# A change to a kernel

A Trainium2 kernel in raw Bass for eight cores. Each change is traced through the code before it is run; then its result is given, and at the end why.

## The inputs

From the reference program:

~~~python
kernel_name = 'mk_lm_tower_d1_tok_ids512_r4_b547d7'
~~~

The reference program's inputs, by name, type and shape, before any split over the cores:

~~~text
x: int32 [32, 512]
L0_tok_emb_weight: float32 [125, 128]
L0_tok_conv_weight: float32 [128, 1, 2]
L0_attn_attention_weights: float32 [128, 128]
L0_ffn_Ins_tk: float32 [1, 16, 128]
L0_ffn_gate_w: float32 [128, 8]
L0_ffn_expert_w: float32 [8, 128, 128]
L0_ffn_expert_b: float32 [8, 128]
L0_ffn_gamma_w: float32 [8, 128]
L0_ffn_beta_w: float32 [8, 128, 128]
L0_ffn_rmod_w: float32 [128, 8]
~~~

## The kernel

This version passes the check below. Parts that the changes do not touch are left out, as marked.

~~~python
import concourse.bass as bass
from concourse import mybir
from contextlib import ExitStack
def tower_kernel(
    nc: bass.Bass,
    tokens: bass.AP,
    emb_weight: bass.AP,
    conv_weight: bass.AP,
    attn_weight: bass.AP,
    instructions: bass.AP,
    gate_weight: bass.AP,
    expert_weight: bass.AP,
# ... lines 13 to 17 left out
):
    fp32 = mybir.dt.float32
    fp16 = mybir.dt.float16
    i32 = mybir.dt.int32
    ALU = mybir.AluOpType
    ACT = mybir.ActivationFunctionType
    AX = mybir.AxisListType
    B, S = tokens.shape
    V, D = emb_weight.shape
    E = gate_weight.shape[1]
    NI = instructions.shape[1]
    P = 128
    J = S // P
    HE = E // 2
# ... lines 32 to 37 stand in the diff
    EXPONENT_BITS = 0x7F800000
    PROJ_SCALE = 2.0 ** -14
    MASKED = -1e30
    H1_STEPS = 2 * QMAX * QMAX
    ATTENDED_MAX = 12.0
    out_rows = out.rearrange("b (p j) d -> b p j d", j=J)
    ctx = ExitStack()
    with ctx:
        def sb(name, shape, dt):
            return ctx.enter_context(nc.sbuf_tensor(name, shape, dt))
        def sem(name):
# ... lines 49 to 58 stand in the diff
        attn_hi = sb("attn_hi", [P, D], fp16)
        attn_lo = sb("attn_lo", [P, D], fp16)
        gate_w = sb("gate_w", [P, E], fp32)
        gate_hi = sb("gate_hi", [P, E], fp16)
        gate_lo = sb("gate_lo", [P, E], fp16)
        expert_w = sb("expert_w", [P, E, D], fp32)
# ... lines 65 to 67 left out
        expert_b = sb("expert_b", [E, D], fp32)
        beta_w = sb("beta_w", [P, E, D], fp32)
        gamma_w = sb("gamma_w", [E, D], fp32)
        gamma_t = sb("gamma_t", [P, E], fp32)
        rmod_w = sb("rmod_w", [P, E], fp32)
        ins_w = sb("ins_w", [NI, D], fp32)
        ins_mean = sb("ins_mean", [P, P], fp32)
        mean_of = sb("mean_of", [P, E, P], fp32)
        column_of = sb("column_of", [P, E, P], fp32)
        own_column = sb("own_column", [E, P], fp32)
        gam_of = sb("gam_of", [E, P], fp32)
        sixteenth = sb("sixteenth", [NI, P], fp32)
        router_gamma = sb("router_gamma", [P, E], fp32)
        gam = sb("gam", [P, E], fp32)
# ... lines 82 to 88 left out
        bias_blocks = sb("bias_blocks", [P, J, D], fp16)
# ... lines 90 to 102 stand in the diff
        inv_step = sb("inv_step", [P, 5], fp32)
        unscale = sb("unscale", [P, 5], fp32)
        h_scale = sb("h_scale", [P, 1], fp32)
        vocab_id = sb("vocab_id", [P, 1], fp32)
        first_wins = sb("first_wins", [P, J, E], fp32)
        minus_half = sb("minus_half", [P, J], fp32)
# ... lines 109 to 115 stand in the diff
        warm = sb("warm", [P, 256], fp16)
# ... lines 117 to 124 stand in the diff
        shift1 = sets("shift1_", [P, J], fp32)
# ... lines 126 to 129 left out
        uT_hi = sets("uT_hi", [P, S], fp16)
        uT_lo = sets("uT_lo", [P, S], fp16)
        pT_hi = sets("pT_hi", [P, S], fp16)
        pT_lo = sets("pT_lo", [P, S], fp16)
# ... lines 134 to 177 left out
        ps_s = [bank(f"ps_s{n}") for n in range(2)]
        ps_y = [bank(f"ps_y{n}") for n in range(2)]
        ps_o = [bank(f"ps_o{n}") for n in range(2)]
        ps_a = bank("ps_a")
# ... lines 182 to 190 stand in the diff
        tokens_made = sem("tokens_made")
# ... lines 192 to 199 stand in the diff
        bias_max_mm = sem("bias_max_mm")
        means_mm = sem("means_mm")
        means_out = sem("means_out")
        mean_masked = sem("mean_masked")
        gam_ready = sem("gam_ready")
        scales_ready = sem("scales_ready")
        centre_made = sem("centre_made")
        gate_mm = sem("gate_mm")
# ... lines 208 to 217 stand in the diff
        experts_ready = sem("experts_ready")
# ... lines 219 to 221 left out
        onehot_ready = sem("onehot_ready")
        h_mm = sem("h_mm")
        h_relu = sem("h_relu")
# ... lines 225 to 231 left out
        uthi_done = sem("uthi_done")
        utlo_done = sem("utlo_done")
        p_mm = sem("p_mm")
        phi_done = sem("phi_done")
        plo_done = sem("plo_done")
# ... lines 237 to 273 left out
        def y_slot(b, j):
# ... lines 275 to 278 left out
            if i % 2:
                return ps_s, (i - 2 if i - 2 > first else None)
            return ps_y, (i - 2 if i - 2 >= first else first - 1)
# ... lines 282 to 297 stand in the diff
                sp.dma_start(out_rows[b, :, :, :], out_sb[b][:, :, :]).then_inc(out_stored, 16)
            for half in range(2):
                js = slice(half * J // 2, (half + 1) * J // 2)
                sp.wait_ge(finished[B - 1], (half + 1) * J // 2)
                sp.dma_start(out_rows[B - 1, :, js, :], out_sb[B - 1][:, js, :]).then_inc(out_stored, 16)
            sp.wait_ge(out_stored, 16 * (B + 1))
        @block.tensor
        def _(pe):
# ... lines 306 to 348 stand in the diff
            def bias_products():
                pe.wait_ge(mean_masked, 1)
                pe.wait_ge(loaded["beta"], 16)
                pe.wait_ge(loaded["bias"], 16)
                pe.wait_ge(expert_hi_done, 2)
                for e in range(E):
                    nc.tensor.matmul(ps_y[0][:, 0:D], mean_of[:, e, :], beta_w[:, e, :], start=(e == 0), stop=False)
# ... lines 356 to 372 stand in the diff
                    for j in range(J):
                        for tap in range(2):
                            toks = onehot[b][0:V, tap + j:tap + j + J * (P - 1) + 1:J]
                            last = nc.tensor.matmul(ps_embed[b][:, j * D:(j + 1) * D], toks,
                                                    (table_hi, table_lo)[part][0:V, tap, :],
                                                    start=(part == 0 and j == 0 and tap == 0),
                                                    stop=(part == 1 and j == J - 1 and tap == 1))
# ... lines 380 to 386 stand in the diff
                    pe.wait_ge(u1_done[b], j + 1)
                    last = nc.tensor.transpose(ps_a[:, j * P:(j + 1) * P], u1[b][:, j, 0:D], ident[:, :])
                last.then_inc(t_mm, 1)
# ... lines 390 to 409 stand in the diff
            def attend(b, s):
# ... lines 411 to 417 stand in the diff
                for t in range(J):
                    last = nc.tensor.matmul(o, probs[b % 2][:, t, s * P:(s + 1) * P], u1[b][:, t, 0:D + 1],
                                            start=(t == 0), stop=(t == J - 1))
                last.then_inc(o_mm, 1)
# ... lines 422 to 428 stand in the diff
                        pe.wait_ge(plo_done, B)
                pe.wait_ge(h2_done, b * 2 + half + 1)
                for j in range(half * J // 2, (half + 1) * J // 2):
                    last = nc.tensor.transpose(ps_ffn[b][:, j * P:(j + 1) * P], h2[b][:, j, :], ident[:, :])
                last.then_inc(h2_mm, 1)
            def gate(b):
                if b == 0:
                    pe.wait_ge(gate_ready, 1)
# ... lines 437 to 454 left out
            def experts(b, j, half):
# ... lines 456 to 469 left out
                for n, (h, w) in enumerate(((h2T_hi, expert_hi), (h2T_hi, expert_lo), (h2T_lo, expert_hi))):
                    last = nc.tensor.matmul(banks[half][:, :], h[b][:, rows], w[:, es, :],
# ... lines 472 to 516 stand in the diff
            experts(0, 0, 0)
# ... lines 518 to 585 left out
            experts(3, 2, 0)
# ... lines 587 to 605 stand in the diff
                act.wait_ge(means_mm, 2)
                nc.scalar.activation(gamma_t[:, :], ps_y[1][:, 0:E], ACT.Copy).then_inc(means_out, 1)
            def experts_hi(half):
                act.wait_ge(scales_ready, 1)
                act.wait_ge(expert_mm, half + 1)
                es = slice(half * HE, (half + 1) * HE)
                centred = ps_y[half][:, :].rearrange("p (e d) -> p e d", e=HE)
                nc.scalar.activation(expert_hi[:, es, :], centred, ACT.Copy, scale=inv_step[:, 2:3])
                nc.scalar.activation(expert_lifted[:, es, :], centred, ACT.Copy, scale=inv_step[:, 2:3])\
                  .then_inc(expert_hi_done, 1)
            def relu(b):
# ... lines 617 to 627 stand in the diff
                                         bias=shift1[b][:, j:j + 1], scale=rstd1[b][:, j:j + 1]).then_inc(u1_done[b], 1)
            def u1_hi(b):
                act.wait_ge(t_mm, b + 1)
                nc.scalar.activation(uT_hi[b][:, :], ps_a[:, :], ACT.Copy, scale=LIFT).then_inc(uthi_done, 1)
            def p_hi(b):
                act.wait_ge(p_mm, b + 1)
                nc.scalar.activation(pT_hi[b][:, :], ps_a[:, :], ACT.Copy, scale=PROJ_SCALE).then_inc(phi_done, 1)
# ... lines 635 to 657 left out
            def y_out(b, j):
# ... lines 659 to 664 left out
                for n in range(HE):
                    y = y_slot(b, j)[0][1][:, n * D:(n + 1) * D]
# ... lines 667 to 694 stand in the diff
# ... lines 695 to 740 left out
        def _(dve):
            count = [0]
            def link(ins):
                count[0] += 1
                ins.then_inc(dve_setup, 1)
                dve.wait_ge(dve_setup, count[0])
            def powers(cols):
# ... lines 748 to 833 stand in the diff
                dve.wait_ge(gam_ready, 1)
                nc.vector.tensor_scalar(gam_y[:, :], gam[:, :], unscale[:, 2:3], None, ALU.mult)\
                  .then_inc(gam_y_ready, 1)
            def measure_bias():
                dve.wait_ge(bias_mm, 1)
# ... lines 839 to 865 stand in the diff
# ... lines 866 to 869 left out
                last.then_inc(mv1_done, 1)
# ... lines 871 to 879 left out
            def u1_lo(b):
                dve.wait_ge(uthi_done, b + 1)
                nc.vector.scalar_tensor_tensor(uT_lo[b][:, :], ps_a[:, :], LIFT, uT_hi[b][:, :],
                                               ALU.mult, ALU.subtract).then_inc(utlo_done, 1)
# ... lines 884 to 963 left out
            def combine_weights(b, n):
# ... lines 965 to 969 left out
                elif n == 2:
                    dve.wait_ge(prob_step, (b + 1) * PROB)
                    ins = nc.vector.tensor_tensor(combine_y[b][:, :, :], picks[b][:, :, :], prob_y[b][:, :, :],
                                                  ALU.mult)
                elif n == 3:
                    ins = nc.vector.tensor_tensor(
# ... lines 976 to 978 left out
                elif n == 4:
                    ins = nc.vector.tensor_tensor(combine[b][:, :, :], picks[b][:, :, :], prob_lift[b][:, :, :],
                                                  ALU.mult)
                else:
                    ins = nc.vector.tensor_tensor(cpack[b][:, :, E:2 * E], combine[b][:, :, :], cpack[b][:, :, 0:E],
# ... lines 984 to 999 left out
            def finish(b, j, tiles):
# ... lines 1001 to 1005 left out
                nc.vector.tensor_tensor(out_sb[b][:, js, :], acc[b][:, js, :],
# ... lines 1007 to 1038 stand in the diff
            stats_1(3)
            aggregate_1(3)
# ... lines 1041 to 1058 stand in the diff
            routing(0, 3)
# ... lines 1060 to 1235 left out
        def _(pool):
            count = [0]
            def link(ins):
                count[0] += 1
# ... lines 1240 to 1255 stand in the diff
                nc.gpsimd.memset(lift[:, :], LIFT)
# ... lines 1257 to 1262 left out
                nc.gpsimd.affine_select(out=own_column[:, :], in_=own_column[:, :], compare_op=ALU.not_equal,
# ... lines 1264 to 1271 stand in the diff
                    nc.gpsimd.memset(cpack[b][:, :, :], 0.0)
# ... lines 1273 to 1299 left out
            def rstd_1(b):
                pool.wait_ge(mv1_done, b + 1)
                nc.gpsimd.tensor_tensor(var1[b][:, :], mv1[b][:, :, 1], eps[:, :], ALU.add).then_inc(var1_done, 1)
                pool.wait_ge(var1_done, b + 1)
                nc.gpsimd.tensor_tensor(rstd1[b][:, :], var1[b][:, :], minus_half[:, :], ALU.pow)\
                  .then_inc(rstd1_done, 1)
# ... lines 1306 to 1349 left out
            def finish_on_pool(b, j, tiles):
# ... lines 1351 to 1355 left out
                nc.gpsimd.tensor_tensor(out_sb[b][:, js, :], acc[b][:, js, :],
                                        odd_sum[i // 2 % 4][:, j % 2:j % 2 + tiles, :], ALU.add)\
                  .then_inc(finished[b], tiles)
            make_consts()
            rstd_1(0)
            mask_means()
            experts_lo(0)
            rstd_1(1)
            experts_lo(1)
            rstd_1(2)
            rstd_1(3)
            split_bias()
            rstd_2(0)
            probabilities(0)
            rstd_2(1)
# ... lines 1371 to 1395 left out
    tokens = _np.ascontiguousarray(inputs['x'])
# ... lines 1397 to 1411 left out
~~~

## The check

Each version is built for the chip and then run in the instruction-level simulator with its race detector on. The run must end, and the outputs must be finite and agree with the reference within bounds. A version can fail by a data race, a semaphore race, a deadlock, NaN or inf, wrong values, a read of memory that it has not written, or a refusal by the build. The simulator fills memory that was never written with NaN and refuses most reads of bytes that still belong to an earlier tile. The race detector takes semaphore waits and drains, with what follows from them, as order. Queue order serves between TensorE's matmuls and transposes, except in the row-tile case below; on another engine it does not order a compute instruction's write after an earlier compute instruction's read, whatever the distance. It also counts as data races, when nothing orders them, two engines on one PSUM bank and 32-partition quadrant, reads included; two matmuls from different row tiles of one tiling mode into one bank and quadrant; and two Pool instructions in which different Q7 cores both read or both write the same 16 partitions, the cores being counted from each operand's start partition. A wait on an engine's compute instruction covers its earlier compute instructions. Most reads of SBUF or PSUM bytes last written under another tensor's name are refused, padding included.

## Change 1, to the kernel above

~~~diff
--- before.py
+++ after.py
@@ -32,6 +32,7 @@
     EPS = 1e-5
     QMAX = 127.0
     ROUND = 12582912.0
+    COARSE = 16.0
     LIFT = 1024.0
     H_LIFT = 2.0 ** 14
     TINY = 1e-30
@@ -49,10 +50,11 @@
             return ctx.enter_context(nc.semaphore(name))
         emb = sb("emb", [P, D], fp32)
         emb_q = sb("emb_q", [P, D], fp32)
-        conv = sb("conv", [P, D * 2], fp32)
-        conv_q = sb("conv_q", [P, D * 2], fp32)
-        taps = sb("taps", [P, 2, D], fp32)
-        table = sb("table", [P, 2, D], fp32)
+        conv = sb("conv", [P, 2], fp32)
+        taps_round = sb("taps_round", [P, 2], fp32)
+        taps_coarse = sb("taps_coarse", [P, 2], fp32)
+        taps_hi = sb("taps_hi", [P, 2], fp16)
+        taps_lo = sb("taps_lo", [P, 2], fp16)
         table_hi = sb("table_hi", [P, 2, D], fp16)
         table_lo = sb("table_lo", [P, 2, D], fp16)
         attn_w = sb("attn_w", [P, D], fp32)
@@ -90,13 +92,12 @@
         lo_rows = sb("lo_rows", [P, J, 16], fp32)
         minus_lo = sb("minus_lo", [P, 1], fp32)
         emb_max = sb("emb_max", [P, 1], fp32)
-        emb_top = sb("emb_top", [1, 1], fp32)
         conv_max = sb("conv_max", [P, 1], fp32)
         weight_max = sb("weight_max", [P, 3], fp32)
-        weight_top = sb("weight_top", [3, 1], fp32)
-        weight_diag = sb("weight_diag", [3, 3], fp32)
+        weight_top = sb("weight_top", [P, 3], fp32)
         bias_max = sb("bias_max", [P, 1], fp32)
-        bias_top = sb("bias_top", [1, 1], fp32)
+        bias_top = sb("bias_top", [P, 1], fp32)
+        quant_top = sb("quant_top", [P, 2], fp32)
         quant_step = sb("quant_step", [P, 2], fp32)
         quant_inv = sb("quant_inv", [P, 2], fp32)
         step_of = sb("step_of", [P, 5], fp32)
@@ -109,7 +110,6 @@
         idle = sb("idle", [P, 2 * B], fp32)
         eps = sb("eps", [P, J], fp32)
         lift = sb("lift", [P, J], fp32)
-        ones = sb("ones", [4, P], fp32)
         ident = sb("ident", [P, P], fp32)
         centre = sb("centre", [P, P], fp32)
         ident16 = sb("ident16", [P, P], fp16)
@@ -117,8 +117,8 @@
         tables_in = sb("tables_in", [P, 1], fp16)
         def sets(name, shape, dt, n=B):
             return [sb(f"{name}{i}", shape, dt) for i in range(n)]
-        y_first = sb("y_first", [P, S], i32)
-        y_rest = sb("y_rest", [P, (B - 1) * S], i32)
+        y = sb("y", [B, S], i32)
+        y_row = sb("y_row", [B, S], fp16)
         onehot = sets("onehot", [P, S + 1], fp16)
         h1 = sets("h1_", [P, J, D], fp32)
         u1 = sets("u1_", [P, J, D + 4], fp32)
@@ -182,9 +182,12 @@
         ps_b = bank("ps_b")
         O_STEP = 256
         ps_embed = [ps_a, ps_o[0], ps_o[1], ps_b]
+        ps_tokens = [ps_y[0], ps_y[1], ps_y[0], ps_y[1]]
+        ps_top = ps_s[0]
+        ps_taps = ps_s[1]
         ps_ffn = [ps_b] * (B - 1) + [ps_a]
         loaded = {n: sem(f"loaded_{n}") for n in ("emb", "conv", "attn", "gate", "expert", "bias", "beta", "small")}
-        y_loaded = [sem(f"y_loaded{n}") for n in range(2)]
+        y_loaded = sem("y_loaded")
         out_stored = sem("out_stored")
         warm_made = sem("warm_made")
         ident_made = sem("ident_made")
@@ -192,8 +195,18 @@
         consts_made = sem("consts_made")
         pool_setup = sem("pool_setup")
         dve_setup = sem("dve_setup")
+        ident16_made = sem("ident16_made")
+        sixteenth_made = sem("sixteenth_made")
+        rows_made = sem("rows_made")
+        rows_mm = sem("rows_mm")
+        conv_max_found = sem("conv_max_found")
+        conv_max_mm = sem("conv_max_mm")
         emb_max_found = sem("emb_max_found")
         emb_max_mm = sem("emb_max_mm")
+        attn_max_found = sem("attn_max_found")
+        attn_max_mm = sem("attn_max_mm")
+        attn_scaled = sem("attn_scaled")
+        attn_hi_done = sem("attn_hi_done")
         weight_max_found = sem("weight_max_found")
         weight_max_mm = sem("weight_max_mm")
         bias_max_found = sem("bias_max_found")
@@ -208,10 +221,8 @@
         expert_mm = sem("expert_mm")
         expert_hi_done = sem("expert_hi_done")
         bias_mm = sem("bias_mm")
-        taps_measured = sem("taps_measured")
-        taps_rounded = sem("taps_rounded")
-        emb_ready = sem("emb_ready")
-        taps_ready = sem("taps_ready")
+        taps_split = sem("taps_split")
+        taps_mm = sem("taps_mm")
         table_ready = sem("table_ready")
         attn_ready = sem("attn_ready")
         gate_ready = sem("gate_ready")
@@ -282,16 +293,10 @@
         block = ctx.enter_context(nc.Block())
         @block.sync
         def _(sp):
-            sp.dma_start(emb[0:V, :], emb_weight).then_inc(loaded["emb"], 16)
-            sp.dma_start(y_first[:, :], tokens[0, :].partition_broadcast(P)).then_inc(y_loaded[0], 16)
+            sp.dma_start(emb[0:112, :], emb_weight[0:112, :]).then_inc(loaded["emb"], 16)
+            sp.dma_start(emb[112:V, :], emb_weight[112:V, :]).then_inc(loaded["emb"], 16)
             sp.dma_start(attn_w[:, :], attn_weight).then_inc(loaded["attn"], 16)
             sp.dma_start(expert_w[:, :, :], expert_weight.rearrange("e l d -> l e d")).then_inc(loaded["expert"], 16)
-            sp.dma_start(y_rest[:, :], tokens[1:B, :].rearrange("b s -> (b s)").partition_broadcast(P))\
-              .then_inc(y_loaded[1], 16)
-            sp.dma_start(ins_w[:, :], instructions[0, :, :]).then_inc(loaded["small"], 16)
-            sp.dma_start(gamma_w[:, :], gamma_weight).then_inc(loaded["small"], 16)
-            sp.dma_start(rmod_w[:, :], rmod_weight).then_inc(loaded["small"], 16)
-            sp.dma_start(expert_b[:, :], expert_bias).then_inc(loaded["bias"], 16)
             sp.dma_start(beta_w[:, :, :], beta_weight.rearrange("e h d -> h e d")).then_inc(loaded["beta"], 16)
             for b in range(B - 1):
                 sp.wait_ge(finished[b], J)
@@ -306,43 +311,68 @@
             def keep_warm(bank, count):
                 for n in range(count):
                     nc.tensor.matmul(bank[:, 0:256], warm[:, 0:P], warm[:, 0:256], start=True, stop=True)
-            def turn_emb_max():
+            def spread_rows(b):
+                pe.wait_ge(ident16_made, 1)
+                if b >= 2:
+                    pe.wait_ge(onehot_ready, b - 1)
+                pe.wait_ge(rows_made, 1)
+                nc.tensor.matmul(ps_y[b % 2][0:V, :], ident16[0:B, b:b + 1].to_broadcast([B, V]), y_row[:, :],
+                                 start=True, stop=True).then_inc(rows_mm, 1)
+            def spread_conv_max():
                 pe.wait_ge(ident_made, 1)
+                pe.wait_ge(conv_max_found, 1)
+                nc.tensor.matmul(ps_s[0][:, 0:P], conv_max[:, :].to_broadcast([P, P]), ident[:, :],
+                                 start=True, stop=True).then_inc(conv_max_mm, 1)
+            def spread_emb_max():
                 pe.wait_ge(emb_max_found, 1)
-                nc.tensor.transpose(ps_s[0][0:1, 0:V], emb_max[0:V, :], ident[0:V, 0:V]).then_inc(emb_max_mm, 1)
-            def spread_emb_max():
-                pe.wait_ge(emb_max_found, 2)
-                nc.tensor.matmul(ps_s[0][:, P:P + 1], ones[0:1, :], emb_top[:, :], start=True, stop=True)\
-                  .then_inc(emb_max_mm, 1)
-            def turn_weight_max():
-                pe.wait_ge(weight_max_found, 3)
-                nc.tensor.transpose(ps_s[1][0:3, 0:P], weight_max[:, :], ident[:, :]).then_inc(weight_max_mm, 1)
+                nc.tensor.matmul(ps_o[1][:, 0:V], emb_max[0:V, :].to_broadcast([V, P]), ident[0:V, 0:V],
+                                 start=True, stop=True).then_inc(emb_max_mm, 1)
+            def spread_taps():
+                pe.wait_ge(taps_split, 1)
+                for part, columns in enumerate((taps_hi, taps_lo)):
+                    for k in range(2):
+                        at = (2 * part + k) * D
+                        last = nc.tensor.matmul(ps_s[1][0:V, at:at + D], columns[:, k:k + 1].to_broadcast([P, V]),
+                                                ident16[:, :], start=True, stop=True)
+                last.then_inc(taps_mm, 1)
+            def spread_attn_max():
+                pe.wait_ge(table_ready, 1)
+                pe.wait_ge(attn_max_found, 1)
+                nc.tensor.matmul(ps_s[0][:, 0:P], weight_max[:, 0:1].to_broadcast([P, P]), ident[:, :],
+                                 start=True, stop=True).then_inc(attn_max_mm, 1)
             def spread_weight_max():
-                pe.wait_ge(weight_max_found, 4)
-                nc.tensor.matmul(ps_s[1][:, P:P + 3], ones[0:3, :], weight_diag[:, :], start=True, stop=True)\
-                  .then_inc(weight_max_mm, 1)
+                pe.wait_ge(means_out, 2)
+                pe.wait_ge(weight_max_found, 2)
+                for n in range(2):
+                    last = nc.tensor.matmul(ps_y[0][:, n * P:(n + 1) * P],
+                                            weight_max[:, n + 1:n + 2].to_broadcast([P, P]), ident[:, :],
+                                            start=True, stop=True)
+                last.then_inc(weight_max_mm, 1)
             def instruction_means():
+                pe.wait_ge(onehot_ready, B)
+                pe.wait_ge(sixteenth_made, 1)
                 pe.wait_ge(loaded["small"], 48)
-                pe.wait_ge(ident_made, 1)
                 nc.tensor.matmul(ps_y[0][:, 0:P], ins_w[:, :], sixteenth[:, :], start=True, stop=True)\
                   .then_inc(means_mm, 1)
                 nc.tensor.transpose(ps_y[1][:, 0:E], gamma_w[:, :], ident[0:E, 0:E]).then_inc(means_mm, 1)
             def mean_products():
                 pe.wait_ge(means_out, 2)
-                pe.wait_ge(table_ready, 1)
-                nc.tensor.matmul(ps_s[0][:, 0:E], ins_mean[:, :], rmod_w[:, :], start=True, stop=True)
-                nc.tensor.matmul(ps_s[0][:, E:2 * E], ins_mean[:, :], gamma_t[:, :], start=True, stop=True)
-                nc.tensor.matmul(ps_s[0][0:E, P:2 * P], gamma_t[:, :], ins_mean[:, :], start=True, stop=True)\
+                nc.tensor.matmul(ps_y[1][:, 0:E], ins_mean[:, :], rmod_w[:, :], start=True, stop=True)
+                nc.tensor.matmul(ps_y[1][:, E:2 * E], ins_mean[:, :], gamma_t[:, :], start=True, stop=True)
+                nc.tensor.matmul(ps_y[1][0:E, P:2 * P], gamma_t[:, :], ins_mean[:, :], start=True, stop=True)\
                   .then_inc(means_mm, 1)
             def centre_gate():
-                pe.wait_ge(scales_ready, 1)
                 pe.wait_ge(centre_made, 1)
-                nc.tensor.matmul(ps_s[1][:, 0:E], centre[:, :], gate_w[:, :], start=True, stop=True)\
+                pe.wait_ge(gam_ready, 1)
+                nc.tensor.matmul(ps_y[1][:, 0:E], centre[:, :], gate_w[:, :], start=True, stop=True)\
                   .then_inc(gate_mm, 1)
             def centre_experts(half):
                 pe.wait_ge(loaded["expert"], 16)
                 pe.wait_ge(centre_made, 1)
-                pe.wait_ge(means_out, 2)
+                if half:
+                    pe.wait_ge(gate_ready, 1)
+                else:
+                    pe.wait_ge(scales_ready, 1)
                 es = slice(half * HE, (half + 1) * HE)
                 nc.tensor.matmul(ps_y[half][:, :], centre[:, :], expert_w[:, es, :], start=True, stop=True)\
                   .then_inc(expert_mm, 1)
@@ -356,17 +386,14 @@
                 pe.wait_ge(gam_ready, 1)
                 nc.tensor.matmul(ps_y[0][:, 0:D], gam_of[:, :], expert_b[:, :], start=False, stop=True)\
                   .then_inc(bias_mm, 1)
-            def turn_bias_max():
+            def spread_bias_max():
                 pe.wait_ge(bias_max_found, 1)
-                nc.tensor.transpose(ps_y[0][0:1, 0:P], bias_max[:, :], ident[:, :]).then_inc(bias_max_mm, 1)
-            def spread_bias_max():
-                pe.wait_ge(bias_max_found, 2)
-                nc.tensor.matmul(ps_y[0][:, P:P + 1], ones[0:1, :], bias_top[:, :], start=True, stop=True)\
-                  .then_inc(bias_max_mm, 1)
+                nc.tensor.matmul(ps_y[0][:, 0:P], bias_max[:, :].to_broadcast([P, P]), ident[:, :],
+                                 start=True, stop=True).then_inc(bias_max_mm, 1)
             def embed(b):
+                pe.wait_ge(onehot_ready, b + 1)
                 if b == 0:
                     pe.wait_ge(table_ready, 1)
-                pe.wait_ge(onehot_ready, b + 1)
                 for part in range(2):
                     if b == 0 and part == 1:
                         pe.wait_ge(table_ready, 2)
@@ -380,7 +407,7 @@
                 last.then_inc(h_mm, 1)
             def turn_u1(b):
                 if b == 0:
-                    pe.wait_ge(h_relu, 1)
+                    pe.wait_ge(h_relu, 2)
                 else:
                     pe.wait_ge(plo_done, b)
                 for j in range(J):
@@ -390,20 +417,20 @@
             def project(b):
                 if b == 0:
                     pe.wait_ge(attn_ready, 1)
-                pe.wait_ge(utlo_done, b + 1)
-                for n, (w, u) in enumerate(((attn_hi, uT_hi), (attn_hi, uT_lo), (attn_lo, uT_hi))):
+                pe.wait_ge(uthi_done, b + 1)
+                for n, (w, u) in enumerate(((attn_hi, uT_hi), (attn_lo, uT_hi), (attn_hi, uT_lo))):
+                    if n == 2:
+                        pe.wait_ge(utlo_done, b + 1)
                     last = nc.tensor.matmul(ps_a[:, :], w[:, :], u[b][:, :], start=(n == 0), stop=(n == 2))
                 last.then_inc(p_mm, 1)
             def scores(b, t):
                 i = b * J + t
-                pe.wait_ge(plo_done, b + 1)
-                if i == 0:
-                    pe.wait_ge(gam_ready, 1)
-                elif i == 1:
-                    pe.wait_ge(gate_ready, 1)
-                else:
+                if i >= 2:
                     pe.wait_ge(tanh_done, i - 1)
-                for n, (u, p) in enumerate(((uT_hi, pT_hi), (uT_hi, pT_lo), (uT_lo, pT_hi))):
+                pe.wait_ge(phi_done, b + 1)
+                for n, (u, p) in enumerate(((uT_hi, pT_hi), (uT_lo, pT_hi), (uT_hi, pT_lo))):
+                    if n == 2:
+                        pe.wait_ge(plo_done, b + 1)
                     last = nc.tensor.matmul(ps_s[t % 2][:, :], u[b][:, t * P:(t + 1) * P], p[b][:, :],
                                             start=(n == 0), stop=(n == 2))
                 last.then_inc(s_mm, 1)
@@ -411,7 +438,7 @@
                 pe.wait_ge(exp_done, (b + 1) * J // 2)
                 if s % 2 == 0:
                     if b == 0:
-                        pe.wait_ge(h_relu, 2 + s // 2)
+                        pe.wait_ge(h_relu, 4 + s // 2 * 2)
                     else:
                         pe.wait_ge(h2_done, (b - 1) * 2 + 1 + s // 2)
                 o = ps_o[s // 2][:, (s % 2) * O_STEP:(s % 2) * O_STEP + D + 1]
@@ -422,7 +449,7 @@
             def turn_h2(b, half):
                 if half == 0:
                     if b == 0:
-                        pe.wait_ge(h_relu, B)
+                        pe.wait_ge(h_relu, 2 * B)
                     elif b < B - 1:
                         pe.wait_ge(acc_init, b)
                     else:
@@ -472,45 +499,51 @@
                                             start=(n == 0), stop=(n == 2))
                 last.then_inc(y_odd_mm if half else y_even_mm, 1)
             pe.wait_ge(warm_made, 1)
-            keep_warm(ps_s[1], 10)
-            turn_emb_max()
-            keep_warm(ps_o[0], 4)
+            keep_warm(ps_b, 11)
+            spread_conv_max()
+            keep_warm(ps_b, 2)
+            spread_rows(0)
+            keep_warm(ps_b, 1)
             spread_emb_max()
-            keep_warm(ps_y[1], 13)
+            spread_rows(1)
+            keep_warm(ps_b, 6)
+            spread_taps()
+            keep_warm(ps_b, 6)
             embed(0)
-            keep_warm(ps_o[1], 4)
-            instruction_means()
-            turn_weight_max()
+            spread_attn_max()
+            spread_rows(2)
+            keep_warm(ps_b, 2)
             embed(1)
-            mean_products()
-            spread_weight_max()
-            centre_experts(0)
-            keep_warm(ps_b, 2)
+            spread_rows(3)
+            keep_warm(ps_b, 8)
+            turn_u1(0)
             embed(2)
-            turn_u1(0)
-            centre_gate()
+            project(0)
             embed(3)
-            project(0)
-            centre_experts(1)
             scores(0, 0)
             scores(0, 1)
             turn_u1(1)
+            instruction_means()
             scores(0, 2)
             scores(0, 3)
-            bias_products()
             project(1)
+            spread_weight_max()
+            mean_products()
             attend(0, 0)
-            turn_bias_max()
             attend(0, 1)
-            spread_bias_max()
+            centre_experts(0)
+            centre_gate()
             turn_u1(2)
             attend(0, 2)
             attend(0, 3)
             scores(1, 0)
             scores(1, 1)
+            centre_experts(1)
+            bias_products()
             turn_h2(0, 0)
             turn_h2(0, 1)
             project(2)
+            spread_bias_max()
             scores(1, 2)
             scores(1, 3)
             gate(0)
@@ -587,19 +620,20 @@
             experts(3, 3, 0)
         @block.scalar
         def _(act):
-            act.dma_start(conv[:, :], conv_weight.rearrange("d o k -> (d o k)").partition_broadcast(P))\
-               .then_inc(loaded["conv"], 16)
-            act.dma_start(gate_w[:, :], gate_weight).then_inc(loaded["gate"], 16)
+            act.dma_start(y[:, :], tokens).then_inc(y_loaded, 16)
+            act.dma_start(conv[:, :], conv_weight.rearrange("d o k -> d (o k)")).then_inc(loaded["conv"], 16)
             act.wait_ge(warm_made, 1)
             nc.scalar.activation(tables_in[:, :], warm[:, 0:1], ACT.Tanh)
-            def quantize_taps():
-                act.wait_ge(taps_measured, 1)
-                nc.scalar.activation(conv_q[:, :], conv[:, :], ACT.Copy, scale=quant_inv[:, 1:2], bias=ROUND)\
-                  .then_inc(taps_rounded, 1)
-                act.wait_ge(taps_rounded, 1)
-                nc.scalar.activation(taps[:, :, :].rearrange("p k d -> p d k"),
-                                     conv_q[:, :].rearrange("p (d k) -> p d k", k=2), ACT.Copy, bias=-ROUND)\
-                  .then_inc(taps_ready, 1)
+            act.dma_start(gate_w[:, :], gate_weight).then_inc(loaded["gate"], 16)
+            act.dma_start(ins_w[:, :], instructions[0, :, :]).then_inc(loaded["small"], 16)
+            act.dma_start(gamma_w[:, :], gamma_weight).then_inc(loaded["small"], 16)
+            act.dma_start(rmod_w[:, :], rmod_weight).then_inc(loaded["small"], 16)
+            act.dma_start(expert_b[:, :], expert_bias).then_inc(loaded["bias"], 16)
+            def attn_out():
+                act.wait_ge(loaded["attn"], 16)
+                act.wait_ge(attn_scaled, 1)
+                nc.scalar.activation(attn_hi[:, :], attn_w[:, :], ACT.Copy, scale=inv_step[:, 0:1])\
+                  .then_inc(attn_hi_done, 1)
             def means_copy():
                 act.wait_ge(means_mm, 1)
                 nc.scalar.activation(ins_mean[:, :], ps_y[0][:, 0:P], ACT.Copy).then_inc(means_out, 1)
@@ -617,11 +651,13 @@
                 if b == 0:
                     act.wait_ge(table_ready, 1)
                 act.wait_ge(h_mm, b + 1)
-                nc.scalar.activation(h1[b][:, :, :], ps_embed[b][:, :].rearrange("p (j d) -> p j d", j=J), ACT.Relu,
-                                     scale=h_scale[:, 0:1]).then_inc(h_relu, 1)
+                halves = 1 if b else 2
+                for half in range(halves):
+                    js = slice(half * J // halves, (half + 1) * J // halves)
+                    nc.scalar.activation(h1[b][:, js, :],
+                                         ps_embed[b][:, :].rearrange("p (j d) -> p j d", j=J)[:, js, :], ACT.Relu,
+                                         scale=h_scale[:, 0:1]).then_inc(h_relu, 2 // halves)
             def norm_1(b):
-                if b == 0:
-                    act.wait_ge(h_relu, 1)
                 act.wait_ge(shift1_done[b], 1)
                 for j in range(J):
                     nc.scalar.activation(u1[b][:, j, 0:D], h1[b][:, j, :], ACT.Identity,
@@ -667,28 +703,28 @@
                     last = nc.scalar.activation(y_odd[i // 2 % 4][:, i % 2, n, :], y, ACT.Copy,
                                                 scale=combine_y[b][:, j, HE + n:HE + n + 1])
                 last.then_inc(y_odd_done, 1)
-            quantize_taps()
             relu(0)
-            means_copy()
+            attn_out()
             relu(1)
-            experts_hi(0)
             u1_hi(0)
             relu(2)
+            p_hi(0)
             relu(3)
-            p_hi(0)
-            experts_hi(1)
             tanh(0, 0)
             tanh(0, 1)
             u1_hi(1)
             tanh(0, 2)
             tanh(0, 3)
+            means_copy()
             exp(0, 0)
+            p_hi(1)
             exp(0, 1)
-            p_hi(1)
             norm_1(2)
+            experts_hi(0)
             u1_hi(2)
             norm_1(3)
             tanh(1, 0)
+            experts_hi(1)
             tanh(1, 1)
             h2_hi(0)
             p_hi(2)
@@ -748,86 +784,91 @@
                 link(nc.vector.tensor_scalar(step_of[:, cols].bitcast(i32), step_of[:, cols].bitcast(i32),
                                              EXPONENT_BITS, None, ALU.bitwise_and))
                 link(nc.vector.reciprocal(inv_step[:, cols], step_of[:, cols]))
-                link(nc.vector.tensor_scalar(inv_step[:, cols], inv_step[:, cols], LIFT, None, ALU.mult))
             def measure_emb():
-                dve.wait_ge(loaded["emb"], 16)
+                dve.wait_ge(loaded["emb"], 32)
                 nc.vector.tensor_reduce(emb_max[0:V, :], emb[0:V, :], AX.X, ALU.max, apply_absolute_value=True)\
                   .then_inc(emb_max_found, 1)
-            def top_emb():
+            def measure_conv():
+                dve.wait_ge(loaded["conv"], 16)
+                nc.vector.tensor_reduce(conv_max[:, :], conv[:, :], AX.X, ALU.max, apply_absolute_value=True)\
+                  .then_inc(conv_max_found, 1)
+            def quant_steps(col, top):
+                link(nc.vector.tensor_reduce(quant_top[:, col:col + 1], top, AX.X, ALU.max))
+                link(nc.vector.tensor_scalar(quant_step[:, col:col + 1], quant_top[:, col:col + 1], 1.0 / QMAX, None,
+                                             ALU.mult))
+                link(nc.vector.reciprocal(quant_inv[:, col:col + 1], quant_step[:, col:col + 1]))
+            def split_taps():
+                dve.wait_ge(conv_max_mm, 1)
+                quant_steps(1, ps_s[0][:, 0:P])
+                nc.vector.tensor_scalar(taps_coarse[:, :], conv[:, :], quant_inv[:, 1:2], COARSE * ROUND,
+                                        ALU.mult, ALU.add)
+                link(nc.vector.tensor_scalar(taps_round[:, :], conv[:, :], quant_inv[:, 1:2], ROUND,
+                                             ALU.mult, ALU.add))
+                link(nc.vector.tensor_scalar(taps_hi[:, :], taps_coarse[:, :], COARSE * ROUND, None, ALU.subtract))
+                nc.vector.scalar_tensor_tensor(taps_lo[:, :], taps_round[:, :], ROUND, taps_hi[:, :],
+                                               ALU.subtract, ALU.subtract).then_inc(taps_split, 1)
+            def scale_emb():
                 dve.wait_ge(emb_max_mm, 1)
-                nc.vector.tensor_reduce(emb_top[:, :], ps_s[0][0:1, 0:V], AX.X, ALU.max).then_inc(emb_max_found, 1)
-            def measure_taps():
-                dve.wait_ge(loaded["conv"], 16)
-                link(nc.vector.tensor_reduce(conv_max[:, :], conv[:, :], AX.X, ALU.max, apply_absolute_value=True))
-                link(nc.vector.tensor_scalar(quant_step[:, 1:2], conv_max[:, :], 1.0 / QMAX, None, ALU.mult))
-                nc.vector.reciprocal(quant_inv[:, 1:2], quant_step[:, 1:2]).then_inc(taps_measured, 1)
-            def scale_emb():
-                dve.wait_ge(emb_max_mm, 2)
-                dve.wait_ge(taps_measured, 1)
-                link(nc.vector.tensor_scalar(quant_step[:, 0:1], ps_s[0][:, P:P + 1], 1.0 / QMAX, None, ALU.mult))
-                link(nc.vector.reciprocal(quant_inv[:, 0:1], quant_step[:, 0:1]))
-                nc.vector.tensor_scalar(emb_q[0:V, :], emb[0:V, :], quant_inv[0:V, 0:1], ROUND,
-                                        ALU.mult, ALU.add)
-                nc.vector.tensor_tensor(h_scale[:, :], quant_step[:, 0:1], quant_step[:, 1:2], ALU.mult)\
-                  .then_inc(emb_ready, 1)
+                quant_steps(0, ps_o[1][:, 0:V])
+                nc.vector.tensor_tensor(h_scale[:, :], quant_step[:, 0:1], quant_step[:, 1:2], ALU.mult)
+                link(nc.vector.tensor_scalar(emb_q[0:V, :], emb[0:V, :], quant_inv[0:V, 0:1], ROUND,
+                                             ALU.mult, ALU.add))
             def make_table():
-                dve.wait_ge(emb_ready, 1)
-                dve.wait_ge(taps_ready, 1)
+                dve.wait_ge(taps_mm, 1)
                 rows = emb_q[0:V, :].unsqueeze(1).to_broadcast([V, 2, D])
-                nc.vector.scalar_tensor_tensor(table_hi[0:V, :, :], rows, ROUND, taps[0:V, :, :],
-                                               ALU.subtract, ALU.mult).then_inc(table_ready, 1)
-                link(nc.vector.scalar_tensor_tensor(table[0:V, :, :], rows, ROUND, taps[0:V, :, :],
-                                                    ALU.subtract, ALU.mult))
-                nc.vector.tensor_tensor(table_lo[0:V, :, :], table[0:V, :, :], table_hi[0:V, :, :], ALU.subtract)\
-                  .then_inc(table_ready, 1)
-            def make_centre():
-                dve.wait_ge(ident_made, 1)
-                nc.vector.tensor_scalar(centre[:, :], ident[:, :], 1.0 / D, None, ALU.subtract)\
-                  .then_inc(centre_made, 1)
-            def measure(name, ap, col):
-                dve.wait_ge(loaded[name], 16)
-                nc.vector.tensor_reduce(weight_max[:, col:col + 1], ap, AX.X if len(ap.shape) == 2 else AX.XY,
-                                        ALU.max, apply_absolute_value=True).then_inc(weight_max_found, 1)
+                for part, table in enumerate((table_hi, table_lo)):
+                    taps = ps_s[1][0:V, 2 * part * D:2 * (part + 1) * D].rearrange("p (k d) -> p k d", k=2)
+                    nc.vector.scalar_tensor_tensor(table[0:V, :, :], rows, ROUND, taps, ALU.subtract, ALU.mult)\
+                      .then_inc(table_ready, 1)
             def measure_attn():
-                measure("attn", attn_w[:, :], 0)
+                dve.wait_ge(loaded["attn"], 16)
+                nc.vector.tensor_reduce(weight_max[:, 0:1], attn_w[:, :], AX.X, ALU.max, apply_absolute_value=True)\
+                  .then_inc(attn_max_found, 1)
             def measure_gate():
-                measure("gate", gate_w[:, :], 1)
+                dve.wait_ge(loaded["gate"], 16)
+                nc.vector.tensor_reduce(weight_max[:, 1:2], gate_w[:, :], AX.X, ALU.max, apply_absolute_value=True)\
+                  .then_inc(weight_max_found, 1)
             def measure_experts():
-                measure("expert", expert_w[:, :, :], 2)
-            def top_weights():
+                dve.wait_ge(loaded["expert"], 16)
+                nc.vector.tensor_reduce(weight_max[:, 2:3], expert_w[:, :, :], AX.XY, ALU.max,
+                                        apply_absolute_value=True).then_inc(weight_max_found, 1)
+            def scale_attn():
+                dve.wait_ge(attn_max_mm, 1)
+                link(nc.vector.tensor_reduce(weight_top[:, 0:1], ps_s[0][:, 0:P], AX.X, ALU.max))
+                link(nc.vector.tensor_scalar(step_of[:, 0:1], weight_top[:, 0:1], 1.0 / LIFT, TINY,
+                                             ALU.mult, ALU.max))
+                powers(slice(0, 1))
+                nc.vector.tensor_scalar(unscale[:, 0:1], step_of[:, 0:1], 1.0 / (LIFT * LIFT * PROJ_SCALE),
+                                        None, ALU.mult).then_inc(attn_scaled, 1)
+            def make_scales():
+                link(nc.vector.tensor_scalar(step_of[:, 3:4], h_scale[:, :], H1_STEPS / LIFT, ATTENDED_MAX / LIFT,
+                                             ALU.mult, ALU.add))
                 dve.wait_ge(weight_max_mm, 1)
-                link(nc.vector.tensor_reduce(weight_top[:, :], ps_s[1][0:3, 0:P], AX.X, ALU.max))
-                nc.vector.tensor_scalar(weight_diag[:, :], ident[0:3, 0:3], weight_top[:, 0:1], None, ALU.mult)\
-                  .then_inc(weight_max_found, 1)
-            def make_scales():
-                dve.wait_ge(table_ready, 1)
-                dve.wait_ge(weight_max_mm, 2)
-                link(nc.vector.tensor_scalar(step_of[:, 0:3], ps_s[1][:, P:P + 3], TINY, None, ALU.max))
-                link(nc.vector.tensor_scalar(step_of[:, 3:4], h_scale[:, :], H1_STEPS, ATTENDED_MAX,
-                                             ALU.mult, ALU.add))
-                powers(slice(0, 4))
-                nc.vector.tensor_scalar(unscale[:, 0:1], step_of[:, 0:1], 1.0 / (LIFT * LIFT * LIFT * PROJ_SCALE),
-                                        None, ALU.mult)
-                nc.vector.tensor_scalar(unscale[:, 1:3], step_of[:, 1:3], step_of[:, 3:4], 1.0 / (LIFT * H_LIFT),
+                link(nc.vector.tensor_reduce(weight_top[:, 1:3], ps_y[0][:, 0:2 * P].rearrange("p (n q) -> p n q", n=2),
+                                             AX.X, ALU.max))
+                link(nc.vector.tensor_scalar(step_of[:, 1:3], weight_top[:, 1:3], 1.0 / LIFT, TINY,
+                                             ALU.mult, ALU.max))
+                powers(slice(1, 4))
+                nc.vector.tensor_scalar(unscale[:, 1:3], step_of[:, 1:3], step_of[:, 3:4], LIFT / H_LIFT,
                                         ALU.mult, ALU.mult)
                 nc.vector.tensor_scalar(unscale[:, 3:4], inv_step[:, 3:4], H_LIFT / LIFT, None, ALU.mult)\
                   .then_inc(scales_ready, 1)
             def split_attn():
-                dve.wait_ge(scales_ready, 1)
-                link(nc.vector.tensor_scalar(attn_hi[:, :], attn_w[:, :], inv_step[:, 0:1], None, ALU.mult))
+                dve.wait_ge(attn_hi_done, 1)
                 nc.vector.scalar_tensor_tensor(attn_lo[:, :], attn_w[:, :], inv_step[:, 0:1], attn_hi[:, :],
                                                ALU.mult, ALU.subtract).then_inc(attn_ready, 1)
             def split_gate():
+                dve.wait_ge(scales_ready, 1)
                 dve.wait_ge(gate_mm, 1)
-                link(nc.vector.tensor_scalar(gate_hi[:, :], ps_s[1][:, 0:E], inv_step[:, 1:2], None, ALU.mult))
-                nc.vector.scalar_tensor_tensor(gate_lo[:, :], ps_s[1][:, 0:E], inv_step[:, 1:2], gate_hi[:, :],
+                link(nc.vector.tensor_scalar(gate_hi[:, :], ps_y[1][:, 0:E], inv_step[:, 1:2], None, ALU.mult))
+                nc.vector.scalar_tensor_tensor(gate_lo[:, :], ps_y[1][:, 0:E], inv_step[:, 1:2], gate_hi[:, :],
                                                ALU.mult, ALU.subtract).then_inc(gate_ready, 1)
             def take_means():
                 dve.wait_ge(means_mm, 3)
                 dve.wait_ge(consts_made, 1)
-                nc.vector.tensor_copy(router_gamma[:, :], ps_s[0][:, 0:E])
-                link(nc.vector.tensor_copy(gam[:, :], ps_s[0][:, E:2 * E]))
-                nc.vector.tensor_tensor(gam_of[:, :], ps_s[0][0:E, P:2 * P], own_column[:, :], ALU.mult)\
+                nc.vector.tensor_copy(router_gamma[:, :], ps_y[1][:, 0:E])
+                link(nc.vector.tensor_copy(gam[:, :], ps_y[1][:, E:2 * E]))
+                nc.vector.tensor_tensor(gam_of[:, :], ps_y[1][0:E, P:2 * P], own_column[:, :], ALU.mult)\
                   .then_inc(gam_ready, 1)
             def scale_gam():
                 dve.wait_ge(scales_ready, 1)
@@ -839,27 +880,27 @@
                 link(nc.vector.tensor_copy(bias_row[:, :], ps_y[0][:, 0:D]))
                 nc.vector.tensor_reduce(bias_max[:, :], bias_row[:, :], AX.X, ALU.max, apply_absolute_value=True)\
                   .then_inc(bias_max_found, 1)
-            def top_bias():
-                dve.wait_ge(bias_max_mm, 1)
-                nc.vector.tensor_reduce(bias_top[:, :], ps_y[0][0:1, 0:P], AX.X, ALU.max).then_inc(bias_max_found, 1)
             def scale_bias():
-                dve.wait_ge(bias_max_mm, 2)
                 dve.wait_ge(consts_made, 1)
                 nc.vector.tensor_reduce(minus_lo[:, :], lo_rows[:, :, :], AX.XY, ALU.min)
-                link(nc.vector.tensor_scalar(step_of[:, 4:5], ps_y[0][:, P:P + 1], TINY, None, ALU.max))
+                dve.wait_ge(bias_max_mm, 1)
+                link(nc.vector.tensor_reduce(bias_top[:, :], ps_y[0][:, 0:P], AX.X, ALU.max))
+                link(nc.vector.tensor_scalar(step_of[:, 4:5], bias_top[:, :], 1.0 / LIFT, TINY, ALU.mult, ALU.max))
                 powers(slice(4, 5))
-                nc.vector.tensor_scalar(unscale[:, 4:5], step_of[:, 4:5], 1.0 / (LIFT * LIFT), None, ALU.mult)\
+                nc.vector.tensor_scalar(unscale[:, 4:5], step_of[:, 4:5], 1.0 / LIFT, None, ALU.mult)\
                   .then_inc(bias_scaled, 1)
             def one_hot(b):
                 if b == 0:
                     dve.wait_ge(tokens_made, 1)
-                dve.wait_ge(y_loaded[min(b, 1)], 16)
-                toks = y_rest[0:V, (b - 1) * S:b * S] if b else y_first[0:V, :]
-                nc.vector.tensor_scalar(onehot[b][0:V, 1:S + 1], toks, float(V - 1), vocab_id[0:V, 0:1],
-                                        ALU.min, ALU.is_equal).then_inc(onehot_ready, 1)
+                dve.wait_ge(rows_mm, b + 1)
+                nc.vector.tensor_scalar(onehot[b][0:V, 1:S + 1], ps_y[b % 2][0:V, :], vocab_id[0:V, 0:1], None,
+                                        ALU.is_equal).then_inc(onehot_ready, 1)
             def stats_1(b):
-                dve.wait_ge(h_relu, b + 1)
                 for j in range(J):
+                    if b == 0 and j % (J // 2) == 0:
+                        dve.wait_ge(h_relu, 1 + 2 * j // J)
+                    elif j == 0:
+                        dve.wait_ge(h_relu, 2 * b + 2)
                     last = nc.vector.bn_stats(stats1[b][:, j, :], h1[b][:, j, :])
                 last.then_inc(st1_done, 1)
             def aggregate_1(b):
@@ -1007,32 +1048,27 @@
                                         odd_sum[i // 2 % 4][:, j % 2:j % 2 + tiles, :], ALU.add)\
                   .then_inc(finished[b], tiles)
             nc.vector.memset(warm[:, :], 0.0).then_inc(warm_made, 1)
-            make_centre()
+            measure_conv()
             measure_emb()
-            top_emb()
-            measure_taps()
-            measure_gate()
-            measure_attn()
+            split_taps()
             scale_emb()
             one_hot(0)
             make_table()
-            measure_experts()
+            measure_attn()
             one_hot(1)
+            scale_attn()
             stats_1(0)
-            top_weights()
             aggregate_1(0)
+            split_attn()
             one_hot(2)
-            make_scales()
+            one_hot(3)
             norm_1_on_vector(0)
-            one_hot(3)
-            split_attn()
-            u1_lo(0)
             stats_1(1)
             aggregate_1(1)
-            take_means()
+            measure_gate()
+            u1_lo(0)
+            measure_experts()
             p_lo(0)
-            scale_gam()
-            split_gate()
             norm_1_on_vector(1)
             stats_1(2)
             aggregate_1(2)
@@ -1041,18 +1077,21 @@
             shift_1(2)
             u1_lo(1)
             shift_1(3)
-            measure_bias()
+            make_scales()
+            take_means()
+            scale_gam()
             p_lo(1)
-            top_bias()
             invert_sums(0, 0)
-            scale_bias()
+            split_gate()
             residual(0, 0)
             u1_lo(2)
             invert_sums(0, 1)
             residual(0, 1)
             stats_2(0)
             aggregate_2(0)
+            measure_bias()
             h2_lo(0)
+            scale_bias()
             p_lo(2)
             routing(0, 1)
             routing(0, 2)
@@ -1240,16 +1279,22 @@
                 ins.then_inc(pool_setup, 1)
                 pool.wait_ge(pool_setup, count[0])
             def make_consts():
-                nc.gpsimd.memset(sixteenth[:, :], 1.0 / NI)
-                nc.gpsimd.memset(ones[:, :], 1.0)
                 link(nc.gpsimd.memset(ident[:, :], 0.0))
                 nc.gpsimd.affine_select(out=ident[:, :], in_=ident[:, :], compare_op=ALU.not_equal, fill=1.0, base=0,
                                         pattern=[[-1, P]], channel_multiplier=1).then_inc(ident_made, 1)
+                pool.wait_ge(ident_made, 1)
+                nc.gpsimd.tensor_copy(ident16[:, :], ident[:, :]).then_inc(ident16_made, 1)
                 nc.gpsimd.iota(vocab_id[:, :], pattern=[[0, 1]], base=0, channel_multiplier=1,
                                allow_small_or_imprecise_dtypes=True)
                 for b in range(B):
                     last = nc.gpsimd.memset(onehot[b][:, 0:1], 0.0)
                 last.then_inc(tokens_made, 1)
+                pool.wait_ge(y_loaded, 16)
+                nc.gpsimd.tensor_scalar(y_row[:, :], y[:, :], float(V - 1), -1.0, ALU.min, ALU.max)\
+                  .then_inc(rows_made, 1)
+                nc.gpsimd.tensor_scalar(centre[:, :], ident[:, :], 1.0 / D, None, ALU.subtract)\
+                  .then_inc(centre_made, 1)
+                nc.gpsimd.memset(sixteenth[:, :], 1.0 / NI).then_inc(sixteenth_made, 1)
                 nc.gpsimd.memset(eps[:, :], EPS)
                 nc.gpsimd.memset(in_block[:, :], 1.0)
                 nc.gpsimd.memset(minus_half[:, :], -0.5)
@@ -1264,8 +1309,6 @@
                                         fill=1.0, base=0, pattern=[[0, P // E], [-1, E]], channel_multiplier=1)
                 nc.gpsimd.affine_select(out=lo_rows[:, :, :], in_=lo_rows[:, :, :], compare_op=ALU.not_equal,
                                         fill=-1.0, base=-16, pattern=[[-32, J], [-1, 16]], channel_multiplier=1)
-                pool.wait_ge(ident_made, 1)
-                nc.gpsimd.tensor_copy(ident16[:, :], ident[:, :])
                 nc.gpsimd.iota(first_wins[:, :, :], pattern=[[0, J], [-1, E]], base=E, channel_multiplier=0,
                                allow_small_or_imprecise_dtypes=True)
                 for b in range(B):
~~~

### Trace

1. The hunks, in order.
 - New constant `COARSE`. `conv` becomes [P,2]. `taps_round/coarse/hi/lo` are new, and `taps`, `table`, `emb_top`, `weight_diag` and `ones` go.
 - `weight_top` and `bias_top` become [P,·], and `quant_top` is new. `y` [B,S] and `y_row` fp16 replace the broadcast tokens.
 - Aliases `ps_tokens`, `ps_top`, `ps_taps` appear, with new semaphores for rows, conv, attn and taps.
 - DMAs: emb is split in two, tokens and conv move to ACT, and the small loads move to ACT.
 - PE: transposes plus spreads become one broadcast matmul each. The mean products move to `ps_y[1]`. The order changes.
 - ACT: `attn_out` is new, and `relu(0)` runs in halves with `h_relu` counting 2 per batch.
 - DVE: scales, taps and table are rewritten. Pool: `ident16` moves earlier; `y_row`, `centre` and `sixteenth` are made there.

2. Shapes. B=4 and S=512 from the name, and J=4. `tokens` is [4,512], D=128 (`ident16` as the rhs fills D columns; four blocks of D fill a bank of 512). V is above 112 and at most 128. `emb` arrives through two DMAs, 16 each, and `measure_emb` waits 32, the full count of both.

3. Token rows. Pool: `y_row = max(min(y, V-1), -1)` to fp16; integers to 127 are exact. `ident16[0:B, b:b+1].to_broadcast([B, V])` as lhsT is K=4, M=V: out[v,s] = y_row[b,s]. The PE waits `ident16_made` and `rows_made`. `vocab_id` comes from Pool under `tokens_made`, and `one_hot(0)` waits for it. Clipping at −1 makes negative tokens match nothing, as the old `min` alone did. The `ident16` copy reads `ident` after a wait on `ident_made`.

4. Bank `ps_y[b%2]`, reuse. `spread_rows(2)` waits `onehot_ready` ≥1 and `spread_rows(3)` ≥2, so DVE has read rows 0 and 1. `instruction_means` waits `onehot_ready` ≥4, after all reads. Closed.

5. Conv maximum and taps. `conv` [P,2] needs conv_weight [D,1,2]: `"d o k -> d (o k)"` gives [128,2]. `spread_conv_max` writes `ps_s[0]` as out[m,n]=conv_max[n], and the reduction over 128 columns gives the global maximum on every partition. `quant_steps` links each stage.
 Then `taps_coarse` = q + 16·ROUND. 16·12582912 = 201326592 lies in [2^27,2^28), with spacing 16, so it rounds to multiples of 16. `taps_hi` is a multiple of 16 up to 128 and `taps_lo` is within ±8 (at a rounding tie, ±9); both are exact. `taps_coarse` itself has no inc; the following link on `taps_round` covers earlier ones, since a wait on a compute instruction covers its engine's earlier compute instructions. `taps_lo` reads `taps_hi` after its link. The product sums `hi + lo` = round(q) exactly.

6. `spread_taps` writes `ps_s[1][0:V]`: column `at` = (2·part+k)·D, out[v,d]=columns[d,k]. Matmul `start=True` on disjoint columns clears only bits, not data. `make_table` views part p as [V,2,D], k outer; matches `table[0:V,tap,:]`. Values: `table_hi` = emb_q·hi, at most 127·128=16256 but a multiple of 16; the factor divided by 16 is 127·8=1016, under 2^11, exact in fp16. `table_lo` ≤127·9=1143, exact. `conv_max` bits could matter in fp16? Not used there.

7. `emb_max` bank `ps_o[1][:,0:V]`: lhsT [V,128], rhs ident[0:V,0:V]; all 128 partitions get emb_max[v]. `spread_emb_max` has no `ident_made` wait, but PE waited it in `spread_conv_max`, earlier on the queue. `embed(2)` overwrites `ps_o[1]`: it waits `onehot_ready` ≥3; `quant_steps(0)` runs before `one_hot(0)` on DVE. Covered.
 `h_scale` has no inc, then the link on `emb_q` covers it; ACT `relu(0)` waits `table_ready`, later on DVE. `make_table` waits `taps_mm`, and `emb_q` was linked.

8. `spread_attn_max` writes `ps_s[0]`, last read by DVE in `split_taps`; `table_ready` ≥1 is later. `scale_attn` reads it; `scores(0,0)` writes `ps_s[0]`. Its order is `phi_done` ≥1, from `p_hi(0)`, after `p_mm`, after `project(0)`'s `attn_ready`, after `split_attn` on DVE, later than `scale_attn`. `scores(0,1)` writes `ps_s[1]`, read by both table instructions; `attn_ready` follows these.

9. `attn_out` on ACT waits `attn_scaled`, set after `powers` linked `inv_step[:,0:1]`. `split_attn` waits `attn_hi_done`. `step_of` = max/1024 masked to a power of two, and `inv_step` now contains LIFT: 1024/pow2(max). Old `unscale0` = step/(LIFT³·PROJ); the new step is old/1024, so 1/(LIFT²·PROJ). Same. `unscale[1:3]`: old s·s3/(LIFT·H_LIFT); new s's/2^20, factor LIFT/H_LIFT gives equality. `unscale3`: inverse includes LIFT either way. `unscale4`: old/(LIFT²) becomes 1/LIFT. Same. TINY 1e-30 matters only for zero weights.

10. Queue deadlock search, PE. `spread_rows(2)` needs `onehot_ready` 1: DVE `one_hot(0)` after `scale_emb`, needing `emb_max_mm`, already issued. `embed(0)` needs `table_ready` 2; `taps_mm` issued. `spread_attn_max` needs `measure_attn`. `embed(1)` needs `one_hot(1)`, which needs `rows_mm` 2, issued. DVE then `scale_attn` needs `attn_max_mm`, issued before `embed(1)`. `stats_1(0)` needs `h_relu` 1, then 2: `relu(0)` increments 1 each. ACT `attn_out` needs `scale_attn`, and `relu(1)` follows. `split_attn` closes. `one_hot(2)` needs `rows_mm` 3, issued; `one_hot(3)` needs `rows_mm` 4, after `embed(1)`. `turn_u1(0)` needs `u1_done[0]` from `norm_1_on_vector(0)`. `stats_1(1)` needs `h_relu` 4: `relu(1)` adds 2. Then `u1_lo(0)` needs `u1_hi(0)` after `t_mm`. The PE's `embed(2)` needs `onehot_ready` 3. No cycle here.

11. `stats_1` values: b=0, j=0 waits 1, j=2 waits 1+4//4=2. b=3 waits 8. `turn_u1(0)` waits 2, overwriting `ps_a` = `ps_embed[0]` after both halves. `attend(0,0)` waits 4 (`relu(1)`, `ps_o[0]`), s=2 waits 6 (`relu(2)`, `ps_o[1]`). `turn_h2(0,0)` waits 8, `ps_b`. Correct. `keep_warm(ps_b, ...)` precedes `embed(3)`, PE only.

12. Middle section. `instruction_means` comes after `turn_u1(1)`; ACT `means_copy` after `tanh(0,3)`, which needs scores(0,3), issued next. PE `spread_weight_max` waits `means_out` 2, from ACT after tanh(0,3), and `project(1)` before it needs `uthi_done` 2 and `utlo_done` 2; DVE `u1_lo(1)` precedes `make_scales`. Good. `spread_weight_max` writes `ps_y[0]`; `ins_mean` copy has finished. `mean_products` writes `ps_y[1]`, after `means_out` 2.
 Pool `mask_means` reads `ins_mean` through semaphores; its body is left out. `make_scales` on DVE waits `weight_max_mm`. `centre_experts(0)` waits `scales_ready`, after the `ps_y[0]` reads. `centre_gate` waits `gam_ready`, after `take_means` read `ps_y[1]`. `centre_experts(1)` waits `gate_ready`; DVE `split_gate` follows `p_lo(1)` and `invert_sums(0,0)`. `p_lo(1)` needs `phi_done` 2: ACT `p_hi(1)` after `exp(0,0)`. `invert_sums` needs `attend(0,·)`, whose `exp_done` ≥2 comes from both exps. PE's `attend(0,*)` precede `turn_u1(2)`; `residual(0,0)` follows `split_gate`. No cycle.

13. ACT: `experts_hi(0)` needs `expert_mm` 1, then `u1_hi(2)` needs `t_mm` 3: `turn_u1(2)` needs `norm_1(2)`, before it. `tanh(1,0)` needs scores(1,0); `experts_hi(1)` needs `expert_mm` 2, issued after scores(1,1). scores(1,1) (i=5) needs `tanh_done` ≥4. `bias_products` waits `expert_hi_done` 2, then `gam_ready`; `mean_masked` and `experts_lo` are Pool. Does Pool read PSUM? It cannot, so `experts_lo` uses `expert_lifted`. PE stalls in `bias_products` for `experts_hi(1)`, behind ACT `tanh(1,0)`, already supplied. `measure_bias` on DVE follows `h2`-side `stats_2(0)`, `residual(0,1)`, `u1_lo(2)`; `h2_lo(0)` follows and needs `h2_hi(0)` after `turn_h2`, which follows `bias_products`. `spread_bias_max` overwrites `ps_y[0]` after `bias_max_found`, which read it. `scale_bias` comes after `h2_lo(0)`: ACT `h2_hi(0)` depends on `turn_h2(0,·)`, before it. `project(2)` needs `utlo_done` 3, earlier on DVE. Closed.
 What closes the first `ps_y[0]` expert write after `scale_bias` lies in left-out lines.

14. Pool hazards. `centre` reads `ident`; `sixteenth` memset has NI partitions; neither writes another's partitions. `y_row` waits `y_loaded`. `onehot` columns 0 are on Pool. `own_column` setup follows the printed memsets. The `y_row` (4 partitions) and others start at partition 0, so core k keeps its partitions. i32 `y` input to a Pool `tensor_scalar` computing in fp32 is legal conversion. DVE operands: `make_table` has one PSUM input; `split_gate` likewise. `ident[0:V,0:V]` was written by Pool under `ident_made`. The ACT read of `inv_step[:,2:3]` in `experts_hi` follows `scales_ready`.

15. PSUM bank conflicts. `spread_conv_max` writes `ps_s[0]` while DVE has not read; `spread_emb_max` uses `ps_o[1]` alone; `keep_warm` uses `ps_b` only, with no reader before `relu(3)`. `spread_rows(1)` uses `ps_y[1]` while DVE reads `ps_y[0]`: different banks. Row tiles: K=4 and K=V≥113 differ in size, K=4 into `ps_y` is followed by other writes to its bank only after DVE reads. `bias_products`'s K=E step keeps its passing form.

16. Forecast: no fault follows from the printed lines. The riskiest new access is `scores(0, 0)` into `ps_s[0]` without its former `gam_ready` wait; the chain `attn_ready` → `p_mm` → `phi_done` closes it. Left-out bodies, notably the expert reuse of `ps_y[0]` after `scale_bias`, keep some doubt. A pass is expected.

Verdict before the run: it passes the check (chance of passing: 77 in 100).

### Result

The version failed with a data race.

~~~text
PsumBankConflict: PSUM bank conflict (core 0): PE WRITE(ps_a) and the earlier DVE READ(ps_a) both use PSUM bank 6, partitions 0-31, and nothing orders them: the earlier instruction is DVE instruction #52 and engine PE is only synchronized with DVE instructions through #41.
Prior Instruction I-1074 : DVE TensorScalarPtr wait:S[uthi_done]>=1 out=[dt.float16@uT_lo0_set:[[512, 128], [1, 512]]] in=[dt.float32@ps_a_set:[[512, 128], [1, 512]], 1024, dt.float16@uT_hi0_set:[[512, 128], [1, 512]]] op0=AluOpType.mult reverse0=False op1=AluOpType.subtract reverse1=False apply_transpose=False is_tensor_scalar_addr=False is_scalar_tensor_tensor=True is_tensor_tensor_scan=False negate_second_output=False  update:S[utlo_done]++1
Current Instruction I-198 :  PE Matmult wait:S[uthi_done]>=1 out=[dt.float32@ps_a_set:[[512, 128], [1, 512]]] in=[dt.float16@uT_hi0_set:[[512, 128], [1, 512]], dt.float16@attn_hi_set:[[128, 128], [1, 128]]] start_tensor_calc=True stop_tensor_calc=False tile_size=(128, 128) tile_position=(0, 0) 
~~~

## Trying a fix

PE I-198 is the first matmul of `project(0)`: it waits `uthi_done` >= 1 and writes `ps_a` (bank 6). DVE I-1074 is `u1_lo(0)`: it waits for the same count, reads `ps_a` and raises `utlo_done`. PE is ordered only through DVE #41; the read is #52. Moving `utlo_done` to `n == 2` leaves two writes of `project(0)` unordered. A wait for `utlo_done` before PE's first write orders it here; waiting for it only at `n == 2`, where `uT_lo` is used, is insufficient. `scores` is unaffected, as it writes `ps_s`.

A second printed fault lies behind this one. Pool calls `mask_means()` before `rstd_1(1)`. It likely waits for `ins_mean`, which now follows `turn_u1(1)`, while `u1_done[1]` likely needs `rstd_1(1)`. That is a cycle, so `rstd_1(1)` must precede `mask_means()`; the patch puts all four `rstd_1` calls there.

~~~diff
--- before.py
+++ after.py
@@ -418,8 +418,6 @@
                 if b == 0:
                     pe.wait_ge(attn_ready, 1)
-                pe.wait_ge(uthi_done, b + 1)
+                pe.wait_ge(utlo_done, b + 1)
                 for n, (w, u) in enumerate(((attn_hi, uT_hi), (attn_lo, uT_hi), (attn_hi, uT_lo))):
-                    if n == 2:
-                        pe.wait_ge(utlo_done, b + 1)
                     last = nc.tensor.matmul(ps_a[:, :], w[:, :], u[b][:, :], start=(n == 0), stop=(n == 2))
                 last.then_inc(p_mm, 1)
@@ -1402,10 +1400,10 @@
             make_consts()
             rstd_1(0)
+            rstd_1(1)
+            rstd_1(2)
+            rstd_1(3)
             mask_means()
             experts_lo(0)
-            rstd_1(1)
             experts_lo(1)
-            rstd_1(2)
-            rstd_1(3)
             split_bias()
             rstd_2(0)
~~~

`utlo_done` follows both the DVE read and, through its own wait, the ACT read of `ps_a`, so every write of `project` is ordered. No count changes. On Pool, the four `rstd_1` calls need only `mv1_done`, which the DVE reaches before `make_scales()`; `mean_masked` is first needed later, in `bias_products()`. The doubt that remains is in left-out waits, such as those of `tanh` and the first reuse of `ps_y[0]` by `experts`. A pass is more likely than not. Chance of passing: 72 in 100.

The patched version passed the check.

The pass confirms that waiting for `utlo_done` first removes the race; nothing was run on a chip. It cures the fault, giving up the overlap of the first two products with `u1_lo`. The Pool cycle was a guess at left-out waits in `mask_means`, so it was not "a second printed fault", and no run tested that reordering alone. "need only `mv1_done`" is false: `rstd_1` also waits for `var1_done`, raised by its own first instruction.

## Why change 1 failed

The rule, from the check's text: two engines on one PSUM bank and quadrant must be ordered, reads included. Before the change, `pe.wait_ge(utlo_done, b + 1)` stood ahead of the first matmul, so one wait guarded both the operand and the bank.

A chip could give wrong results: the Trainium skill's PSUM page says a TensorE write meeting a VectorE read on one bank and quadrant raises `PSUM_COLLISION`, with wrong data for the reader. The matmul could also overwrite the transposed `u1` before `uT_lo` is computed.

The trace in hindsight. No step tested the hunk in `project`. Step 8 used `project(0)` only as a link, and step 12 said "`project(1)` before it needs `uthi_done` 2 and `utlo_done` 2" without noticing that the second wait now follows two writes to `ps_a`. Step 15 listed bank conflicts but never `ps_a`. Listing the readers of the transposed `u1` in that bank, `u1_hi` and `u1_lo`, both printed, would have shown the gap.

Steps 12 and 13 also left the printed order of Pool's calls out of the deadlock search. `mask_means()` stood before `rstd_1(1)`, while `means_copy()` had moved behind `tanh(0, 3)`. Whether that closes a cycle rests on left-out waits; the patched version has all four `rstd_1` calls first.

Other slips, on which the failure does not turn: step 1 says that the conv load moves to ACT, but `act` issued it before the change too; only its access pattern and its place in the queue changed. Also, step 5's ±9 for `taps_lo` cannot occur, since q lies within 8 of `taps_hi`, an integer, and rounding q to an integer keeps it within 8. Step 6's 127·9 is therefore only a loose bound, and exactness stands. Step 12's "PE's `attend(0,*)` precede `turn_u1(2)`" is false: `attend(0, 2)` and `attend(0, 3)` are issued after it, although this makes no cycle. Step 8's chain for the reuse of `ps_s` through `phi_done` holds. Step 16's "no fault follows from the printed lines" is false, since both accesses of the race are printed. It named `scores(0, 0)` as riskiest, which was the wrong access: `scores` writes `ps_s`, so its split wait does not repeat this fault.

To carry over. When a wait is moved later to the instruction that uses its operand, check whether it also guarded the output bank: list every earlier access by another engine, read or write, to the bank and quadrants that the first matmul overwrites, and find the order that covers each.
